# A change to a kernel

A Trainium2 kernel in raw Bass. Each change is traced through the code before it is run; then its result is given, and at the end why.

## The inputs

From the reference program:

~~~python
kernel_name = 'mk_seq_postln_d1_jaxref_r4_10acc4'
_drawn_inputs = setup_inputs
def setup_inputs(seed: int=0):
    np.random.seed(seed)
    _w = jnp.asarray
    def _L0_attn_setup():
        import jax, jax.numpy as jnp
        import numpy as np
        D_MODEL = 256
        D_STATE = 16
        D_CONV = 4
        EXPAND = 2
        D_INNER = EXPAND * D_MODEL
        DT_RANK = D_MODEL // 16
        BATCH = 4
        SEQ = 512
        key = jax.random.key(seed)
        ks = jax.random.split(key, 9)
        s = lambda k, shape, sc: jax.random.normal(k, shape, jnp.float32) * sc
        x = s(ks[0], (BATCH, SEQ, D_MODEL), 1.0)
        W_in = s(ks[1], (2 * D_INNER, D_MODEL), D_MODEL ** (-0.5))
        conv_w = s(ks[2], (D_INNER, D_CONV), D_CONV ** (-0.5))
        conv_b = s(ks[3], (D_INNER,), 0.02)
        W_xproj = s(ks[4], (DT_RANK + 2 * D_STATE, D_INNER), D_INNER ** (-0.5))
        W_dt = s(ks[5], (D_INNER, DT_RANK), DT_RANK ** (-0.5))
        b_dt = jax.random.uniform(ks[6], (D_INNER,), jnp.float32, -4.0, -1.0)
        A_log = jnp.log(jnp.tile(jnp.arange(1, D_STATE + 1, dtype=jnp.float32), (D_INNER, 1)))
        D_skip = jnp.ones((D_INNER,), jnp.float32)
        W_out = s(ks[7], (D_MODEL, D_INNER), D_INNER ** (-0.5))
        return dict(x=x, W_in=W_in, conv_w=conv_w, conv_b=conv_b, W_xproj=W_xproj, W_dt=W_dt, b_dt=b_dt, A_log=A_log, D_skip=D_skip, W_out=W_out)
    _L0_attn_in = _L0_attn_setup()
    def _L0_ffn_setup():
        import jax, jax.numpy as jnp
        import numpy as np
        DIM = 256
        HIDDEN = 768
        SCALE = 1.0 / 127.0
        def _dequant(w_int, dtype):
            return w_int.astype(dtype) * jnp.asarray(SCALE, dtype)
        key = jax.random.key(seed)
        k_x, k_g, k_u, k_d = jax.random.split(key, 4)
        x = jax.random.normal(k_x, (4, 512, DIM), dtype=jnp.float32)
        w_gate = jax.random.randint(k_g, (HIDDEN, DIM), -127, 128, dtype=jnp.int32)
        w_up = jax.random.randint(k_u, (HIDDEN, DIM), -127, 128, dtype=jnp.int32)
        w_down = jax.random.randint(k_d, (DIM, HIDDEN), -127, 128, dtype=jnp.int32)
        return {'x': x, 'w_gate': w_gate, 'w_up': w_up, 'w_down': w_down}
    _L0_ffn_in = _L0_ffn_setup()
    _d = {'L0_attn_x': _L0_attn_in['x'], 'L0_attn_W_in': _L0_attn_in['W_in'], 'L0_attn_conv_w': _L0_attn_in['conv_w'], 'L0_attn_conv_b': _L0_attn_in['conv_b'], 'L0_attn_W_xproj': _L0_attn_in['W_xproj'], 'L0_attn_W_dt': _L0_attn_in['W_dt'], 'L0_attn_b_dt': _L0_attn_in['b_dt'], 'L0_attn_A_log': _L0_attn_in['A_log'], 'L0_attn_D_skip': _L0_attn_in['D_skip'], 'L0_attn_W_out': _L0_attn_in['W_out'], 'L0_ffn_w_gate': _L0_ffn_in['w_gate'], 'L0_ffn_w_up': _L0_ffn_in['w_up'], 'L0_ffn_w_down': _L0_ffn_in['w_down']}
    _x0 = _d['L0_attn_x']
    _d['L0_attn_x'] = jax.random.normal(jax.random.fold_in(jax.random.key(seed), 1), (8, 1024, 256), dtype=_x0.dtype)
    del _x0
    return _d
def setup_inputs(seed=0):
    import zlib
    import numpy as np
    out = dict(_drawn_inputs(seed))
    spreads = {'L0_attn_D_skip': (1.0, 0.2)}
    factors = {'L0_attn_conv_b': 4.852}
    for name, (base, spread) in spreads.items():
        noise = np.random.default_rng([zlib.crc32(name.encode()), seed]).standard_normal(out[name].shape)
        drawn = base * np.exp(spread * noise) if base else spread * noise
        out[name] = jnp.asarray(drawn.astype(out[name].dtype))
    for name, factor in factors.items():
        out[name] = (out[name] * factor).astype(out[name].dtype)
    return out
~~~

## The kernel

This version passes the check below.

~~~python
from contextlib import ExitStack
import concourse.bass as bass
from concourse import mybir
P = 128
T = 512
TB = T // P
TS = 32
DM = 256
DI = 512
CB = DI // P
N = 16
R = 16
KW = 4
HD = 768
HB = HD // P
DH = DM // P
EPS = 1e-5
QUADS = CB * N // 4
STEPS = CB * N
EXP_LN_SET = "natural_log_exp_and_others"
ALU = mybir.AluOpType
ACT = mybir.ActivationFunctionType
F32 = mybir.dt.float32
I32 = mybir.dt.int32
PE_SIDE = {
    (0, 0): [("xi", 0)], (0, 1): [("gT", 0)], (0, 2): [("xi", 1)], (0, 3): [("gT", 1)],
    (1, 0): [("xi", 2)], (1, 1): [("gT", 2)], (1, 2): [("xi", 3)], (1, 3): [("gT", 3)],
    (2, 0): [("z", 0)], (2, 1): [("out", 0)], (2, 3): [("z", 1)],
    (3, 0): [("out", 1)], (3, 1): [("z", 2)], (3, 3): [("z", 3)],
    (4, 0): [("out", 2)], (4, 2): [("out", 3)], (5, 1): [("xproj", 0)],
    (5, 3): [("x1T", 0)], (6, 0): [("dt", 0)], (6, 1): [("dt", 1), ("x1T", 1)],
    (6, 2): [("dt", 2)], (6, 3): [("dt", 3)],
    (7, 1): [("gate", 0)], (7, 3): [("up", 0)], (8, 1): [("gate", 1)], (8, 3): [("up", 1)],
    (9, 1): [("gate", 2)], (9, 3): [("up", 2)], (10, 1): [("gate", 3)], (10, 3): [("up", 3)],
    (11, 1): [("gate", 4)], (11, 3): [("up", 4)], (12, 1): [("gate", 5)], (12, 3): [("up", 5)],
    (13, 2): [("down", 0)], (14, 0): [("down", 1)], (14, 2): [("down", 2)], (15, 1): [("down", 3)],
}
ACT_SIDE = {
    (0, 1): [("xi", 0)], (0, 2): [("gT", 0)], (0, 3): [("xi", 1)],
    (1, 0): [("gT", 1)], (1, 1): [("xi", 2)], (1, 2): [("gT", 2)], (1, 3): [("xi", 3)],
    (2, 0): [("gT", 3)], (2, 1): [("z", 0)], (3, 0): [("z", 1)], (3, 2): [("z", 2)],
    (4, 0): [("z", 3)],
    (5, 2): [("xproj", 0)], (6, 0): [("x1T", 0)], (6, 2): [("x1T", 1)],
    (7, 2): [("tanh", 0)], (8, 2): [("tanh", 1)], (9, 2): [("tanh", 2)], (10, 2): [("tanh", 3)],
    (11, 2): [("tanh", 4)], (12, 2): [("tanh", 5)],
    (13, 0): [("log", 0)], (14, 2): [("log", 1)],
}
SILU_QUAD = 4
SILU_ORDER = [
    ("side", 0), ("decay", 0), ("hT", 0), ("decay", 1), ("hT", 1), ("side", 1), ("decay", 2), ("side", 2),
    ("decay", 3), ("side", 3),
    ("u", 0), ("u", 1), ("hT", 2), ("u", 2), ("u", 3), ("hT", 3), ("sz", 0), ("sz", 1), ("hT", 4),
    ("sz", 2), ("sz", 3), ("decay", 4), ("side", 4), ("decay", 5), ("hT", 5), ("side", 5),
    ("decay", 6), ("hT", 6), ("side", 6), ("decay", 7), ("hT", 7), ("side", 7),
]
DVE_SIDE = {
    (0, 0): [("dt_half", 1)], (0, 2): [("conv", 0, 0)], (0, 3): [("conv", 0, 1)],
    (1, 0): [("conv", 1, 0), ("gate_y", 3)],
    (1, 1): [("conv", 1, 1)],
    (1, 2): [("norm2", 0), ("conv", 2, 0)], (1, 3): [("conv", 2, 1)],
    (2, 0): [("conv", 3, 0)], (2, 1): [("conv", 3, 1)], (2, 3): [("r1", 0)],
    (3, 1): [("r1", 1)], (4, 1): [("r1", 2)], (4, 3): [("r1", 3)], (5, 0): [("norm1", 0)],
    (5, 1): [("gate_y", 0)], (6, 1): [("xb", 0)], (6, 2): [("xb", 1)],
    (6, 3): [("xb", 2)], (7, 0): [("xb", 3)], (7, 1): [("min", 0)],
    (7, 3): [("gs", 0)], (8, 1): [("hid", 0)], (8, 3): [("gs", 1)], (9, 1): [("gate_y", 1), ("hid", 1)],
    (9, 3): [("gs", 2)], (10, 1): [("hid", 2)], (10, 3): [("gs", 3)], (11, 1): [("hid", 3)],
    (11, 3): [("gs", 4)], (12, 1): [("hid", 4)], (12, 3): [("gs", 5)], (13, 1): [("hid", 5), ("gate_y", 2)],
    (13, 3): [("dt_half", 0), ("min", 1)],
    (14, 0): [("r2", 0)], (14, 2): [("r2", 1)], (15, 0): [("r2", 2)], (15, 2): [("r2", 3)],
}
class Chunk:
    def __init__(self, row, half):
        self.row, self.half = row, half
    def __add__(self, d):
        return Chunk(self.row, self.half + d)
    @property
    def parity(self):
        return self.half % 2
    def count(self, per, i):
        return self.row * (2 * per) + (self.half * per + i)
    def tokens(self):
        return self.row * (2 * T) + self.half * T
def wait(eng, sem, value):
    if not isinstance(value, int) or value > 0:
        eng.wait_ge(sem, value)
def decay_bank(parity, i):
    return (i + parity) % 3
def decay_before(parity, i):
    if i >= 3:
        return i - 3
    bank = decay_bank(parity, i)
    return max(j for j in range(STEPS) if decay_bank(1 - parity, j) == bank) - STEPS
def mamba_ffn(nc, x, xT, W_inT, conv_w, conv_b, W_xT, W_dtT, b_dt, A_log, D_skip, W_outT,
              w_gT, w_uT, w_dT, out):
    ROWS = x.shape[0] // (2 * T)
    bc_dram = nc.dram_tensor("bc_scratch", [2 * N, T], F32, kind="Internal").ap()
    with ExitStack() as ctx:
        def sb(name, shape, dt=F32):
            return ctx.enter_context(nc.sbuf_tensor(name, shape, dt))
        def pb(name):
            return ctx.enter_context(nc.psum_tensor(name, [P, 512], F32))
        def sem(name):
            return ctx.enter_context(nc.semaphore(name))
        w_in = sb("w_in", [P, DH, 2 * DI])
        w_x = sb("w_x", [P, CB, R + 2 * N])
        w_dt = sb("w_dt", [R, DI])
        w_out = sb("w_out", [P, CB, DM])
        w_g = sb("w_g", [P, DH, HD])
        w_u = sb("w_u", [P, DH, HD])
        w_d = sb("w_d", [P, HB, DM])
        cw = sb("cw", [P, CB, KW])
        cbias = sb("cbias", [P, CB])
        bdt = sb("bdt", [P, CB])
        dsk = sb("dsk", [P, CB])
        a_neg = sb("a_neg", [P, CB, N])
        ident = sb("ident", [P, P])
        diag_d = sb("diag_d", [P, CB, P])
        of_token = sb("of_token", [P, TS])
        half_neg = sb("half_neg", [P, TB])
        eps = sb("eps", [P, TB])
        spare = sb("spare", [P, 1])
        xt = sb("xt", [P, 2, DH, T])
        res = sb("res", [P, TB, DM])
        xi = sb("xi", [P, 2, KW - 1 + T])
        hist = sb("hist", [P, CB, KW - 1])
        acc = sb("acc", [P, CB, T])
        u = sb("u", [P, 2, CB, T])
        dt = sb("dt", [P, CB, T])
        dtu = sb("dtu", [P, CB, T])
        sz = sb("sz", [P, TB, DI])
        b_all = sb("b_all", [P, N, T])
        c_col = sb("c_col", [P, 4, N])
        diag_c = sb("diag_c", [P, 4, N, TS])
        dbl = sb("dbl", [R + 2 * N, T])
        drive = sb("drive", [P, 4, 2, T])
        h = sb("h", [P, 2, T, 4])
        state = sb("state", [P, STEPS])
        hT = sb("hT", [P, 4, T])
        yg = sb("yg", [P, TB, DI])
        hid = sb("hid", [P, HB, T])
        stats = sb("stats", [P, 2, TB, 6])
        mv = sb("mv", [P, 2, TB, 2])
        var = sb("var", [P, 2, TB])
        rstd = sb("rstd", [P, 2, TB])
        decay = [pb(f"decay{i}") for i in range(3)]
        tp = [pb(f"tp{i}") for i in range(2)]
        yb = pb("yb")
        bx = pb("bx")
        by = pb("by")
        l_w = sem("l_w"); l_xt = [sem("l_xt0"), sem("l_xt1")]; l_res = sem("l_res")
        st_bc = sem("st_bc"); l_c = sem("l_c"); l_b = [sem(f"l_b{g}") for g in range(4)]
        st_out = sem("st_out")
        p_t = sem("p_t"); p_y = sem("p_y"); p_xi = sem("p_xi"); p_z = sem("p_z"); p_x = sem("p_x")
        p_dt = sem("p_dt"); p_gT = sem("p_gT"); p_out = sem("p_out"); p_x1T = sem("p_x1T")
        p_gate = sem("p_gate"); p_up = sem("p_up"); p_down = sem("p_down")
        a_da = sem("a_da"); a_ev = sem("a_ev"); a_xi = sem("a_xi"); a_u = sem("a_u"); a_z = sem("a_z")
        a_sz = sem("a_sz"); a_dbl = sem("a_dbl"); a_e = sem("a_e"); a_ln = sem("a_ln")
        a_gT = sem("a_gT"); a_x1T = sem("a_x1T"); a_th = sem("a_th"); a_set = sem("a_set")
        v_h = sem("v_h"); v_st = sem("v_st"); v_yg = sem("v_yg"); v_conv = sem("v_conv")
        v_xb = sem("v_xb"); v_mn = sem("v_mn"); v_dt = sem("v_dt"); v_dtu = sem("v_dtu")
        v_r1 = sem("v_r1"); v_s1 = sem("v_s1"); v_x1 = sem("v_x1"); v_gs = sem("v_gs")
        v_hid = sem("v_hid"); v_r2 = sem("v_r2"); v_s2 = sem("v_s2"); v_o = sem("v_o")
        v_set = sem("v_set")
        g_set = sem("g_set"); g_dr = sem("g_dr"); g_dc = sem("g_dc")
        g_n = [sem("g_n1"), sem("g_n2")]
        loads = [
            (w_in[:, :, :], W_inT.rearrange("(a p) n -> p a n", p=P)),
            (w_x[:, :, :], W_xT.rearrange("(a p) n -> p a n", p=P)),
            (w_dt[:, :], W_dtT),
            (w_out[:, :, :], W_outT.rearrange("(a p) n -> p a n", p=P)),
            (w_g[:, :, :].bitcast(I32), w_gT.rearrange("(a p) n -> p a n", p=P)),
            (w_u[:, :, :].bitcast(I32), w_uT.rearrange("(a p) n -> p a n", p=P)),
            (w_d[:, :, :].bitcast(I32), w_dT.rearrange("(a p) n -> p a n", p=P)),
            (cw[:, :, :], conv_w.rearrange("(a p) n -> p a n", p=P)),
            (cbias[:, :], conv_b),
            (bdt[:, :], b_dt),
            (dsk[:, :], D_skip),
            (a_neg[:, :, :], A_log.rearrange("(a p) n -> p a n", p=P)),
        ]
        ALL_LOADED = 16 * len(loads)
        SETUP_V = 8
        block = ctx.enter_context(nc.Block())
        @block.sync
        def _(eng):
            def load_xt(k):
                eng.dma_start(xt[:, k.parity, :, :],
                              xT[:, bass.ds(k.tokens(), T)].rearrange("(a p) t -> p a t", p=P))\
                   .then_inc(l_xt[k.parity], 16)
            def spread_bc(k):
                wait(eng, a_dbl, k.count(1, 1))
                eng.dma_start(bc_dram, dbl[R:R + 2 * N, :]).then_inc(st_bc, 16)
                wait(eng, st_bc, k.count(16, 16))
                for n in range(N):
                    g, s = n // 4, n % 4
                    eng.dma_start(c_col[s:P - 3 + s:4, g, :], bc_dram[N + n, :].rearrange("(b t) -> t b", t=TS),
                                  allow_slow_non_contiguous=True).then_inc(l_c, 16)
            def load_b(g):
                src = bc_dram[4 * g:4 * g + 4, :].rearrange("(o n) t -> o n t", o=1)
                eng.dma_start(b_all[:, 4 * g:4 * g + 4, :], src.to_broadcast([P, 4, T]))\
                   .then_inc(l_b[g], 16)
            def store(k):
                wait(eng, v_o, k.count(4, 4))
                eng.dma_start(out[bass.ds(k.tokens(), T), :].rearrange("(a p) d -> p a d", p=P),
                              res[:, :, :]).then_inc(st_out, 16)
            def load_res(k):
                wait(eng, st_out, k.count(16, 0))
                eng.dma_start(res[:, :, :],
                              x[bass.ds(k.tokens(), T), :].rearrange("(a p) d -> p a d", p=P))\
                   .then_inc(l_res, 16)
            def chunk(k, tail, head, more, late=True):
                if late:
                    store(k + -2)
                if tail:
                    load_res(k + -1)
                if head:
                    spread_bc(k + 1)
                if more:
                    if tail:
                        wait(eng, p_up, k.count(6, 0))
                    else:
                        wait(eng, p_z, k.count(4, 4))
                    load_xt(k + 2)
                if head:
                    for g in range(4):
                        wait(eng, g_dr, k.count(32, 24 + 2 * g + 2))
                        load_b(g)
            for dst, src in loads:
                eng.dma_start(dst, src).then_inc(l_w, 16)
            load_xt(Chunk(0, 0))
            load_xt(Chunk(0, 1))
            spread_bc(Chunk(0, 0))
            for g in range(4):
                load_b(g)
            for half in range(2):
                chunk(Chunk(0, half), half == 1, True, True, False)
            with eng.Fori(1, ROWS - 1) as row:
                for half in range(2):
                    chunk(Chunk(row, half), True, True, True)
            for half in range(2):
                chunk(Chunk(ROWS - 1, half), True, half == 0, False)
            kl = Chunk(ROWS - 1, 1)
            store(kl + -1)
            load_res(kl)
            store(kl)
            eng.wait_ge(st_out, 2 * ROWS * 16)
        @block.gpsimd
        def _(eng):
            def drive_unit(k, j):
                cb, n = j // 8, 2 * (j % 8)
                wait(eng, v_h, k.count(STEPS, 2 * (j - 4) + 2))
                if cb == 0 and n % 4 == 0:
                    wait(eng, l_b[n // 4], k.count(16, 16))
                if j % 16 == 0:
                    wait(eng, v_dtu, k.count(2, j // 16 + 1))
                src = dtu[:, cb, :].rearrange("p (o t) -> p o t", o=1).to_broadcast([P, 2, T])
                nc.gpsimd.tensor_tensor(drive[:, j % 4, :, :], src, b_all[:, n:n + 2, :],
                                        ALU.mult).then_inc(g_dr, 1)
            def diagonals(k, g):
                if g == 0:
                    wait(eng, l_c, k.count(16 * N, 16 * N))
                wait(eng, p_y, k.count(64, -64 + 4 * (12 + g) + 4))
                mask = of_token[:, :].rearrange("p (o t) -> p o t", o=1).to_broadcast([P, N, TS])
                col = c_col[:, g, :].rearrange("p (b o) -> p b o", o=1).to_broadcast([P, N, TS])
                nc.gpsimd.tensor_tensor(diag_c[:, g, :, :], mask, col, ALU.mult).then_inc(g_dc, 1)
            def inverse_std(k, norm):
                wait(eng, (v_s1, v_s2)[norm], k.count(8, 8))
                nc.gpsimd.tensor_tensor(var[:, norm, :], mv[:, norm, :, 1], eps[:, :], ALU.add)\
                  .then_inc(g_n[norm], 1)
                eng.wait_ge(g_n[norm], k.count(2, 1))
                nc.gpsimd.tensor_tensor(rstd[:, norm, :], var[:, norm, :], half_neg[:, :], ALU.pow)\
                  .then_inc(g_n[norm], 1)
            def chunk(k, tail, head, late=True):
                for q in range(QUADS):
                    drive_unit(k, 2 * q)
                    drive_unit(k, 2 * q + 1)
                    if q == 1 and late:
                        inverse_std(k + -2, 1)
                    if q == 4 and tail:
                        inverse_std(k + -1, 0)
                    if q in (0, 1):
                        diagonals(k, q + 2)
                    if q in (14, 15) and head:
                        diagonals(k + 1, q - 14)
            nc.gpsimd.memset(ident[:, :], 0.0).then_inc(g_set, 1)
            nc.gpsimd.memset(half_neg[:, :], -0.5).then_inc(g_set, 1)
            nc.gpsimd.memset(eps[:, :], EPS).then_inc(g_set, 1)
            nc.gpsimd.memset(of_token[:, :], 1.0).then_inc(g_set, 1)
            eng.wait_ge(g_set, 4)
            nc.gpsimd.affine_select(out=ident[:, :], in_=ident[:, :], compare_op=ALU.not_equal, fill=1.0,
                                    base=0, pattern=[[-1, P]], channel_multiplier=1).then_inc(g_set, 1)
            eng.wait_ge(g_set, 5)
            for base, sign in ((0, 1), (3, -1)):
                nc.gpsimd.affine_select(out=of_token[:, :], in_=of_token[:, :], compare_op=ALU.is_ge,
                                        fill=0.0, base=base, pattern=[[-4 * sign, TS]],
                                        channel_multiplier=sign).then_inc(g_set, 1)
                eng.wait_ge(g_set, 6 if sign > 0 else 7)
            diagonals(Chunk(0, 0), 0)
            diagonals(Chunk(0, 0), 1)
            for half in range(2):
                chunk(Chunk(0, half), half == 1, True, False)
            with eng.Fori(1, ROWS - 1) as row:
                for half in range(2):
                    chunk(Chunk(row, half), True, True)
            for half in range(2):
                chunk(Chunk(ROWS - 1, half), True, half == 0)
            inverse_std(Chunk(ROWS - 1, 0), 1)
            inverse_std(Chunk(ROWS - 1, 1), 0)
            inverse_std(Chunk(ROWS - 1, 1), 1)
        @block.scalar
        def _(eng):
            act = nc.scalar.activation
            def decay_step(k, i):
                cb, n = i // N, i % N
                wait(eng, v_h, k.count(STEPS, decay_before(k.parity, i) + 1))
                if i % 32 == 0:
                    wait(eng, v_dt, k.count(2, i // 32 + 1))
                act(decay[decay_bank(k.parity, i)][:, :], dt[:, cb, :], ACT.Exp,
                    scale=a_neg[:, cb, n:n + 1]).then_inc(a_da, 1)
            def evacuate(k, g):
                wait(eng, p_t, k.count(64, g + 1))
                wait(eng, p_y, k.count(64, g - 3))
                act(hT[:, g % 4, :], tp[g % 2][:, :], ACT.Copy).then_inc(a_ev, 1)
            def copy_xi(k, cb):
                wait(eng, p_xi, k.count(4, cb + 1))
                if cb >= 2:
                    wait(eng, v_conv, k.count(24, 6 * (cb - 1)))
                else:
                    wait(eng, v_dt, k.count(2, 0))
                act(xi[:, cb % 2, KW - 1:], bx[:, :], ACT.Copy).then_inc(a_xi, 1)
            def copy_z(k, tb):
                wait(eng, p_z, k.count(4, tb + 1))
                wait(eng, v_yg, k.count(4, 0))
                act(sz[:, tb, :], bx[:, :], ACT.Copy).then_inc(a_z, 1)
            def silu_u(k, cb):
                wait(eng, v_conv, k.count(24, 6 * (cb + 1)))
                wait(eng, p_y, k.count(64, -64))
                act(u[:, k.parity, cb, :], acc[:, cb, :], ACT.Silu).then_inc(a_u, 1)
            def silu_z(k, tb):
                eng.wait_ge(a_z, k.count(4, tb + 1))
                act(sz[:, tb, :], sz[:, tb, :], ACT.Silu).then_inc(a_sz, 1)
            def copy_dbl(k):
                wait(eng, p_x, k.count(1, 1))
                wait(eng, st_bc, k.count(16, 0))
                act(dbl[:, :], bx[0:R + 2 * N, :], ACT.Copy).then_inc(a_dbl, 1)
            def softplus_log(k, half):
                tmp = xi[:, :, 0:T]
                wait(eng, v_mn, k.count(2, half + 1))
                act(tmp, tmp, ACT.Exp).then_inc(a_e, 1)
                eng.wait_ge(a_e, k.count(2, half + 1))
                act(tmp, tmp, ACT.Ln, bias=1.0).then_inc(a_ln, 1)
            def copy_gT(k, cb):
                wait(eng, p_gT, k.count(4, cb + 1))
                act(hid[:, cb, :], by[:, :], ACT.Copy).then_inc(a_gT, 1)
            def copy_x1T(k, dh):
                wait(eng, p_x1T, k.count(2, dh + 1))
                act(xt[:, (k.parity + 1) % 2, dh, :], by[:, :], ACT.Copy).then_inc(a_x1T, 1)
            def tanh_gate(k, m):
                wait(eng, p_gate, k.count(6, m + 1))
                act(hid[:, m, :], bx[:, :], ACT.Tanh, scale=0.5).then_inc(a_th, 1)
            def side(k, q, j, tail, head):
                for what, i in ACT_SIDE.get((q, j), []):
                    if what == "xi" and head:
                        copy_xi(k + 1, i)
                    if what == "z":
                        copy_z(k, i)
                    if what == "xproj" and head:
                        copy_dbl(k + 1)
                    if what == "log" and head:
                        if i == 0:
                            nc.scalar.preload_act_table_set(EXP_LN_SET)
                        softplus_log(k + 1, i)
                    if what == "gT" and tail:
                        copy_gT(k + -1, i)
                    if what == "x1T" and tail:
                        copy_x1T(k + -1, i)
                    if what == "tanh" and tail:
                        tanh_gate(k + -1, i)
            def decays(k, q, j, head):
                i = 4 * q + 2 + j
                if i < STEPS:
                    decay_step(k, i)
                elif head:
                    decay_step(k + 1, i - STEPS)
            def evacuations(k, q, j, first):
                if q >= 1:
                    evacuate(k, 4 * (q - 1) + j)
                elif not first:
                    evacuate(k + -1, 60 + j)
            def silu_quads(k, q, tail, head):
                for step in SILU_ORDER:
                    what, i = step
                    if what == "decay":
                        decays(k, q + i // 4, i % 4, head)
                    if what == "hT":
                        evacuations(k, q + i // 4, i % 4, False)
                    if what == "side":
                        side(k, q + i // 4, i % 4, tail, head)
                    if what == "u" and head:
                        silu_u(k + 1, i)
                    if what == "sz":
                        silu_z(k, i)
            def chunk(k, tail, head, first=False):
                q = 0
                while q < QUADS:
                    if q == SILU_QUAD:
                        silu_quads(k, q, tail, head)
                        q += 2
                        continue
                    for j in range(4):
                        decays(k, q, j, head)
                        evacuations(k, q, j, first)
                        side(k, q, j, tail, head)
                    q += 1
            eng.wait_ge(l_w, ALL_LOADED)
            act(a_neg[:, :, :], a_neg[:, :, :], ACT.Exp).then_inc(a_set, 1)
            k0 = Chunk(0, 0)
            for cb in range(CB):
                copy_xi(k0, cb)
            for cb in range(CB):
                silu_u(k0, cb)
            copy_dbl(k0)
            nc.scalar.preload_act_table_set(EXP_LN_SET)
            for half in range(2):
                softplus_log(k0, half)
            eng.wait_ge(v_set, SETUP_V)
            decay_step(k0, 0)
            decay_step(k0, 1)
            for half in range(2):
                chunk(Chunk(0, half), half == 1, True, half == 0)
            with eng.Fori(1, ROWS - 1) as row:
                for half in range(2):
                    chunk(Chunk(row, half), True, True)
            for half in range(2):
                chunk(Chunk(ROWS - 1, half), True, half == 0)
            kl = Chunk(ROWS - 1, 1)
            for g in range(60, 64):
                evacuate(kl, g)
            for cb in range(CB):
                copy_gT(kl, cb)
            for dh in range(DH):
                copy_x1T(kl, dh)
            for m in range(HB):
                tanh_gate(kl, m)
        @block.vector
        def _(eng):
            tt, ts, stt = nc.vector.tensor_tensor, nc.vector.tensor_scalar, nc.vector.scalar_tensor_tensor
            def scan(k, i):
                q = i // 4
                wait(eng, a_da, k.count(STEPS, i + 1))
                if i % 2 == 0:
                    wait(eng, g_dr, k.count(32, i // 2 + 1))
                if i % 4 == 0:
                    wait(eng, p_t, k.count(64, 4 * (q - 1)))
                start = 0.0
                if k.parity:
                    start = state[:, i:i + 1]
                    if i == 0:
                        eng.wait_ge(v_st, k.count(QUADS // 2, QUADS // 2))
                elif i % 4 == 0 and q >= 2:
                    eng.wait_ge(v_st, k.count(QUADS // 2, q - 1))
                nc.vector.tensor_tensor_scan(h[:, q % 2, :, i % 4], decay[decay_bank(k.parity, i)][:, :],
                                             drive[:, (i // 2) % 4, i % 2, :], start, ALU.mult, ALU.add)\
                  .then_inc(v_h, 1)
            def save_state(k, q):
                eng.wait_ge(v_h, k.count(STEPS, 4 * q + 4))
                nc.vector.tensor_copy(state[:, 4 * q:4 * q + 4], h[:, q % 2, T - 1, :]).then_inc(v_st, 1)
            def gate_y(k, cb):
                wait(eng, p_y, k.count(64, 16 * (cb + 1)))
                if cb == 0:
                    wait(eng, a_sz, k.count(4, 4))
                    wait(eng, p_gT, k.count(4, 0))
                cols = slice(cb * P, (cb + 1) * P)
                tt(yg[:, :, cols], yb[:, :].rearrange("p (a c) -> p a c", c=P), sz[:, :, cols], ALU.mult)\
                    .then_inc(v_yg, 1)
            def conv(k, cb, part):
                s = cb % 2
                done = 6 * cb
                if part == 0:
                    wait(eng, v_conv, k.count(24, done))
                    wait(eng, v_dtu, k.count(2, 0))
                    if k.parity:
                        nc.vector.tensor_copy(xi[:, s, 0:KW - 1], hist[:, cb, :]).then_inc(v_conv, 1)
                    else:
                        nc.vector.memset(xi[:, s, 0:KW - 1], 0.0).then_inc(v_conv, 1)
                    wait(eng, a_xi, k.count(4, cb + 1))
                    wait(eng, a_u, k.count(4, 0))
                    eng.wait_ge(v_conv, k.count(24, done + 1))
                    nc.vector.tensor_copy(hist[:, cb, :], xi[:, s, T:T + KW - 1])\
                      .then_inc(v_conv, 1)
                    ts(acc[:, cb, :], xi[:, s, 3:3 + T], cw[:, cb, 3:4], cbias[:, cb:cb + 1],
                       ALU.mult, ALU.add).then_inc(v_conv, 1)
                    taps = (2,)
                else:
                    taps = (1, 0)
                for tap in taps:
                    eng.wait_ge(v_conv, k.count(24, done + 5 - tap))
                    stt(acc[:, cb, :], xi[:, s, tap:tap + T], cw[:, cb, tap:tap + 1], acc[:, cb, :],
                        ALU.mult, ALU.add).then_inc(v_conv, 1)
            def add_bias(k, cb):
                wait(eng, p_dt, k.count(4, cb + 1))
                if cb == 0:
                    wait(eng, a_u, k.count(4, 4))
                ts(acc[:, cb, :], bx[:, :], bdt[:, cb:cb + 1], None, ALU.add).then_inc(v_xb, 1)
            def clamp(k, half):
                eng.wait_ge(v_xb, k.count(4, 2 * half + 2))
                if half == 1:
                    eng.wait_ge(v_dt, k.count(2, 1))
                else:
                    eng.wait_ge(v_conv, k.count(24, 24))
                ts(xi[:, :, 0:T], acc[:, 2 * half:2 * half + 2, :], 40.0, None, ALU.min).then_inc(v_mn, 1)
            def dt_half(k, half):
                two = slice(2 * half, 2 * half + 2)
                wait(eng, a_ln, k.count(2, half + 1))
                wait(eng, a_da, k.count(STEPS, -STEPS + 32 * (half + 1)))
                tt(dt[:, two, :], acc[:, two, :], xi[:, :, 0:T], ALU.max).then_inc(v_dt, 1)
                eng.wait_ge(v_dt, k.count(2, half + 1))
                wait(eng, a_u, k.count(4, 4))
                wait(eng, g_dr, k.count(32, -32 + 16 * (half + 1)))
                tt(dtu[:, two, :], dt[:, two, :], u[:, k.parity, two, :], ALU.mult).then_inc(v_dtu, 1)
            def add_and_stats(k, tb, norm, ready, bank, done, stat):
                wait(eng, ready, k.count(4, tb + 1))
                if norm == 0 and tb == 0:
                    wait(eng, l_res, k.count(16, 16))
                tt(res[:, tb, :], bank[:, 0:DM], res[:, tb, :], ALU.add).then_inc(done, 1)
                eng.wait_ge(done, k.count(4, tb + 1))
                nc.vector.bn_stats(stats[:, norm, tb, :], res[:, tb, :]).then_inc(stat, 1)
                eng.wait_ge(stat, k.count(8, 2 * tb + 1))
                nc.vector.memset(spare[:, :], 0.0)
                nc.vector.bn_aggr(mv[:, norm, tb, :], stats[:, norm, tb, :]).then_inc(stat, 1)
            def normalise(k, norm, done):
                wait(eng, g_n[norm], k.count(2, 2))
                for tb in range(TB):
                    ts(res[:, tb, :], res[:, tb, :], mv[:, norm, tb, 0:1], rstd[:, norm, tb:tb + 1],
                       ALU.subtract, ALU.mult).then_inc(done, 1)
            def gate_silu(k, m):
                wait(eng, a_th, k.count(6, m + 1))
                stt(hid[:, m, :], hid[:, m, :], 1.0, bx[:, :], ALU.add, ALU.mult).then_inc(v_gs, 1)
            def hidden(k, m):
                wait(eng, p_up, k.count(6, m + 1))
                eng.wait_ge(v_gs, k.count(6, m + 1))
                tt(hid[:, m, :], by[:, :], hid[:, m, :], ALU.mult).then_inc(v_hid, 1)
            def side(k, q, j, tail, head, first, late):
                for what, i, *part in DVE_SIDE.get((q, j), []):
                    if what == "dt_half":
                        if i == 1:
                            dt_half(k, 1)
                        elif head:
                            dt_half(k + 1, 0)
                    if what == "conv" and head:
                        conv(k + 1, i, part[0])
                    if what == "gate_y":
                        if i < 3:
                            gate_y(k, i)
                        elif not first:
                            gate_y(k + -1, 3)
                    if what == "xb" and head:
                        add_bias(k + 1, i)
                    if what == "min" and head:
                        clamp(k + 1, i)
                    if what == "r1" and tail:
                        add_and_stats(k + -1, i, 0, p_out, by, v_r1, v_s1)
                    if what == "norm1" and tail:
                        normalise(k + -1, 0, v_x1)
                    if what == "gs" and tail:
                        gate_silu(k + -1, i)
                    if what == "hid" and tail:
                        hidden(k + -1, i)
                    if what == "r2" and tail:
                        add_and_stats(k + -1, i, 1, p_down, (by, bx)[i % 2], v_r2, v_s2)
                    if what == "norm2" and late:
                        normalise(k + -2, 1, v_o)
            def chunk(k, tail, head, first=False, late=True):
                for q in range(QUADS):
                    for j in range(4):
                        scan(k, 4 * q + j)
                        side(k, q, j, tail, head, first, late)
                    if not k.parity:
                        save_state(k, q)
            eng.wait_ge(l_w, ALL_LOADED)
            for w, s in ((w_g, 1.0 / 127.0), (w_u, 1.0 / 127.0)):
                ts(w[:, :, :], w[:, :, :].bitcast(I32), s, None, ALU.mult).then_inc(v_set, 1)
            ts(w_d[:, :, :], w_d[:, :, :].bitcast(I32), 1.0 / 127.0, 0.5, ALU.mult, ALU.mult)\
                .then_inc(v_set, 1)
            eng.wait_ge(g_set, 5)
            for cb in range(CB):
                ts(diag_d[:, cb, :], ident[:, :], dsk[:, cb:cb + 1], None, ALU.mult).then_inc(v_set, 1)
            eng.wait_ge(a_set, 1)
            ts(a_neg[:, :, :], a_neg[:, :, :], -1.0, None, ALU.mult).then_inc(v_set, 1)
            k0 = Chunk(0, 0)
            for cb in range(CB):
                conv(k0, cb, 0)
                conv(k0, cb, 1)
            for cb in range(CB):
                add_bias(k0, cb)
            clamp(k0, 0)
            dt_half(k0, 0)
            clamp(k0, 1)
            for half in range(2):
                chunk(Chunk(0, half), half == 1, True, half == 0, False)
            with eng.Fori(1, ROWS - 1) as row:
                for half in range(2):
                    chunk(Chunk(row, half), True, True)
            for half in range(2):
                chunk(Chunk(ROWS - 1, half), True, half == 0)
            kl = Chunk(ROWS - 1, 1)
            normalise(kl + -1, 1, v_o)
            gate_y(kl, 3)
            for tb in range(TB):
                add_and_stats(kl, tb, 0, p_out, by, v_r1, v_s1)
            normalise(kl, 0, v_x1)
            for m in range(HB):
                gate_silu(kl, m)
                hidden(kl, m)
            for tb in range(TB):
                add_and_stats(kl, tb, 1, p_down, (by, bx)[tb % 2], v_r2, v_s2)
            normalise(kl, 1, v_o)
        @block.tensor
        def _(eng):
            mm = nc.tensor.matmul
            def transposes(k, g):
                q, f = g // 4, g % 4
                if f == 0:
                    wait(eng, v_h, k.count(STEPS, 4 * q + 4))
                wait(eng, a_ev, k.count(64, g - 1))
                for b in range(4):
                    t0 = (4 * f + b) * TS
                    last = nc.tensor.transpose(tp[g % 2][:, b * P:(b + 1) * P],
                                               h[:, q % 2, t0:t0 + TS, :].rearrange("p t s -> p (t s)"), ident[:, :])
                last.then_inc(p_t, 1)
            def skip_term(k, cb):
                wait(eng, v_yg, k.count(4, cb))
                wait(eng, a_u, k.count(4, 4))
                for tb in range(TB):
                    mm(yb[:, tb * P:(tb + 1) * P], u[:, k.parity, cb, tb * P:(tb + 1) * P],
                       diag_d[:, cb, :], start=tb == 0, stop=False, skip_group_check=True)
            def sum_states(k, g):
                q, f = g // 4, g % 4
                if g % 16 == 0:
                    skip_term(k, g // 16)
                if g < 16 and f == 0:
                    wait(eng, g_dc, k.count(4, q + 1))
                wait(eng, a_ev, k.count(64, g + 1))
                for b in range(4):
                    last = mm(yb[b * TS:(b + 1) * TS, f * P:(f + 1) * P], diag_c[:, q % 4, 4 * f + b, :],
                              hT[:, g % 4, b * P:(b + 1) * P], start=False, stop=q % 4 == 3,
                              skip_group_check=True)
                last.then_inc(p_y, 1)
            def product(bank, pairs, done):
                for i, (lhsT, rhs) in enumerate(pairs):
                    last = mm(bank, lhsT, rhs, start=i == 0, stop=i == len(pairs) - 1)
                last.then_inc(done, 1)
            def in_xi(k, cb, tail_before):
                if cb == 0:
                    wait(eng, l_xt[k.parity], k.row * 16 + (k.half // 2 + 1) * 16)
                    if tail_before:
                        wait(eng, v_r2, k.count(4, -8))
                    else:
                        wait(eng, v_xb, k.count(4, 0))
                else:
                    wait(eng, a_xi, k.count(4, cb))
                product(bx[:, :], [(w_in[:, d, cb * P:(cb + 1) * P], xt[:, k.parity, d, :])
                                   for d in range(DH)], p_xi)
            def in_z(k, tb, head):
                if tb == 0 and head:
                    wait(eng, a_xi, k.count(4, 8))
                if tb == 0 and not head:
                    wait(eng, v_r2, k.count(4, -4))
                if tb > 0:
                    wait(eng, a_z, k.count(4, tb))
                product(bx[:, :], [(xt[:, k.parity, d, tb * P:(tb + 1) * P], w_in[:, d, DI:2 * DI])
                                   for d in range(DH)], p_z)
            def x_proj(k, z_before):
                wait(eng, a_z, z_before)
                wait(eng, a_xi, k.count(4, 4))
                wait(eng, a_u, k.count(4, 4))
                product(bx[0:R + 2 * N, :], [(w_x[:, c, :], u[:, k.parity, c, :]) for c in range(CB)], p_x)
            def dt_proj(k, cb):
                if cb == 0:
                    wait(eng, a_dbl, k.count(1, 1))
                else:
                    wait(eng, v_xb, k.count(4, cb))
                product(bx[:, :], [(w_dt[:, cb * P:(cb + 1) * P], dbl[0:R, :])], p_dt)
            def turn_gated(k, cb):
                wait(eng, v_yg, k.count(4, cb + 1))
                if cb == 0:
                    wait(eng, v_r2, k.count(4, -1))
                else:
                    wait(eng, a_gT, k.count(4, cb))
                for tb in range(TB):
                    last = nc.tensor.transpose(by[:, tb * P:(tb + 1) * P],
                                               yg[:, tb, cb * P:(cb + 1) * P], ident[:, :])
                last.then_inc(p_gT, 1)
            def out_proj(k, tb):
                if tb == 0:
                    wait(eng, a_gT, k.count(4, 4))
                else:
                    wait(eng, v_r1, k.count(4, tb))
                product(by[:, 0:DM], [(hid[:, c, tb * P:(tb + 1) * P], w_out[:, c, :])
                                      for c in range(CB)], p_out)
            def turn_x1(k, dh):
                if dh == 0:
                    wait(eng, v_x1, k.count(4, 4))
                else:
                    wait(eng, a_x1T, k.count(2, 1))
                for tb in range(TB):
                    last = nc.tensor.transpose(by[:, tb * P:(tb + 1) * P],
                                               res[:, tb, dh * P:(dh + 1) * P], ident[:, :])
                last.then_inc(p_x1T, 1)
            def gate_up(k, m, weight, bank, done):
                x1 = xt[:, (k.parity + 1) % 2, :, :]
                product(bank[:, :], [(weight[:, d, m * P:(m + 1) * P], x1[:, d, :])
                                     for d in range(DH)], done)
            def gate(k, m, before):
                if m == 0:
                    wait(eng, a_x1T, k.count(2, 2))
                    wait(eng, *before)
                else:
                    wait(eng, v_gs, k.count(6, m))
                gate_up(k, m, w_g, bx, p_gate)
            def up(k, m):
                if m == 0:
                    wait(eng, a_x1T, k.count(2, 2))
                else:
                    wait(eng, v_hid, k.count(6, m))
                gate_up(k, m, w_u, by, p_up)
            def down(k, tb):
                if tb < 2:
                    wait(eng, v_hid, k.count(6, 6))
                else:
                    wait(eng, v_r2, k.count(4, tb - 1))
                product((by, bx)[tb % 2][:, 0:DM], [(hid[:, m, tb * P:(tb + 1) * P], w_d[:, m, :])
                                                    for m in range(HB)], p_down)
            def side(k, q, j, tail, head, tail_before):
                for what, i in PE_SIDE.get((q, j), []):
                    if what == "xi" and head:
                        in_xi(k + 1, i, tail_before)
                    if what == "z":
                        in_z(k, i, head)
                    if what == "xproj" and head:
                        x_proj(k + 1, k.count(4, 4))
                    if what == "dt" and head:
                        dt_proj(k + 1, i)
                    if what == "gT" and tail:
                        turn_gated(k + -1, i)
                    if what == "out" and tail:
                        out_proj(k + -1, i)
                    if what == "x1T" and tail:
                        turn_x1(k + -1, i)
                    if what == "gate" and tail:
                        gate(k + -1, i, (v_xb, (k + 1).count(4, 4)) if head else (a_z, k.count(4, 4)))
                    if what == "up" and tail:
                        up(k + -1, i)
                    if what == "down" and tail:
                        down(k + -1, i)
            def chunk(k, tail, head, first=False, second=False):
                for q in range(QUADS):
                    for j in range(4):
                        g = 4 * (q - 1) + j
                        if g >= 0:
                            transposes(k, g)
                        elif not first:
                            transposes(k + -1, 64 + g)
                        side(k, q, j, tail, head, not (first or second))
                        if g >= 1:
                            sum_states(k, g - 1)
                        elif not first:
                            sum_states(k + -1, 63 + g)
            eng.wait_ge(l_w, ALL_LOADED)
            eng.wait_ge(g_set, 5)
            eng.wait_ge(v_set, SETUP_V)
            k0 = Chunk(0, 0)
            for cb in range(CB):
                in_xi(k0, cb, False)
            x_proj(k0, 0)
            for cb in range(CB):
                dt_proj(k0, cb)
            for half in range(2):
                chunk(Chunk(0, half), half == 1, True, half == 0, half == 1)
            with eng.Fori(1, ROWS - 1) as row:
                for half in range(2):
                    chunk(Chunk(row, half), True, True)
            for half in range(2):
                chunk(Chunk(ROWS - 1, half), True, half == 0)
            kl = Chunk(ROWS - 1, 1)
            for g in range(60, 64):
                transposes(kl, g)
                sum_states(kl, g - 1)
            sum_states(kl, 63)
            for cb in range(CB):
                turn_gated(kl, cb)
            for tb in range(TB):
                out_proj(kl, tb)
            for dh in range(DH):
                turn_x1(kl, dh)
            for m in range(HB):
                gate(kl, m, (v_r2, kl.count(4, 0)))
                up(kl, m)
            for tb in range(TB):
                down(kl, tb)
def kernel(L0_attn_x, L0_attn_W_in, L0_attn_conv_w, L0_attn_conv_b, L0_attn_W_xproj, L0_attn_W_dt,
           L0_attn_b_dt, L0_attn_A_log, L0_attn_D_skip, L0_attn_W_out, L0_ffn_w_gate, L0_ffn_w_up,
           L0_ffn_w_down):
    import numpy as np
    import concourse.bacc as bacc
    from concourse.bass_utils import run_bass_kernel_spmd
    def columns(v):
        return np.asarray(v).reshape(-1, P).T
    x = np.ascontiguousarray(L0_attn_x).reshape(-1, DM)
    arrays = {
        "x": x, "xT": x.T, "W_inT": L0_attn_W_in.T, "conv_w": L0_attn_conv_w, "conv_b": columns(L0_attn_conv_b),
        "W_xT": L0_attn_W_xproj.T, "W_dtT": L0_attn_W_dt.T, "b_dt": columns(L0_attn_b_dt), "A_log": L0_attn_A_log,
        "D_skip": columns(L0_attn_D_skip), "W_outT": L0_attn_W_out.T, "w_gT": L0_ffn_w_gate.T,
        "w_uT": L0_ffn_w_up.T, "w_dT": L0_ffn_w_down.T,
    }
    arrays = {f"in_{k}": np.ascontiguousarray(v) for k, v in arrays.items()}
    nc = bacc.Bacc("TRN2", target_bir_lowering=False, num_devices=1)
    args = [nc.dram_tensor(k, v.shape, mybir.dt.from_np(v.dtype), kind="ExternalInput").ap()
            for k, v in arrays.items()]
    out = nc.dram_tensor("out", x.shape, F32, kind="ExternalOutput").ap()
    mamba_ffn(nc, *args, out)
    got = run_bass_kernel_spmd(nc, [arrays], core_ids=[0]).results[0]["out"]
    return got.reshape(L0_attn_x.shape)
~~~

## The check

Each version is built for the chip and then run in the instruction-level simulator with its race detector on. The run must end, and the outputs must be finite and agree with the reference within bounds. A version can fail by a data race, a semaphore race, a deadlock, NaN or inf, wrong values, a read of memory that it has not written, or a refusal by the build. The simulator fills memory that was never written with NaN and refuses most reads of bytes that still belong to an earlier tile.

## Change 1, to the kernel above

~~~diff
--- before.py
+++ after.py
@@ -4,6 +4,7 @@
 P = 128
 T = 512
 TB = T // P
+G = 32
 TS = 32
 DM = 256
 DI = 512
@@ -103,7 +104,7 @@
             return ctx.enter_context(nc.semaphore(name))
         w_in = sb("w_in", [P, DH, 2 * DI])
         w_x = sb("w_x", [P, CB, R + 2 * N])
-        w_dt = sb("w_dt", [R, DI])
+        w_dt = sb("w_dt", [P, DI])
         w_out = sb("w_out", [P, CB, DM])
         w_g = sb("w_g", [P, DH, HD])
         w_u = sb("w_u", [P, DH, HD])
@@ -131,7 +132,7 @@
         b_all = sb("b_all", [P, N, T])
         c_col = sb("c_col", [P, 4, N])
         diag_c = sb("diag_c", [P, 4, N, TS])
-        dbl = sb("dbl", [R + 2 * N, T])
+        dbl = sb("dbl", [P, 2, P])
         drive = sb("drive", [P, 4, 2, T])
         h = sb("h", [P, 2, T, 4])
         state = sb("state", [P, STEPS])
@@ -166,7 +167,7 @@
         loads = [
             (w_in[:, :, :], W_inT.rearrange("(a p) n -> p a n", p=P)),
             (w_x[:, :, :], W_xT.rearrange("(a p) n -> p a n", p=P)),
-            (w_dt[:, :], W_dtT),
+            *[(w_dt[G * b:G * b + R, :], W_dtT) for b in range(TB)],
             (w_out[:, :, :], W_outT.rearrange("(a p) n -> p a n", p=P)),
             (w_g[:, :, :].bitcast(I32), w_gT.rearrange("(a p) n -> p a n", p=P)),
             (w_u[:, :, :].bitcast(I32), w_uT.rearrange("(a p) n -> p a n", p=P)),
@@ -188,7 +189,8 @@
                    .then_inc(l_xt[k.parity], 16)
             def spread_bc(k):
                 wait(eng, a_dbl, k.count(1, 1))
-                eng.dma_start(bc_dram, dbl[R:R + 2 * N, :]).then_inc(st_bc, 16)
+                eng.dma_start(bc_dram.rearrange("n (b t) -> b n t", b=TB),
+                              dbl[:, 1, :].rearrange("(b n) t -> b n t", b=TB)).then_inc(st_bc, 16)
                 wait(eng, st_bc, k.count(16, 16))
                 for n in range(N):
                     g, s = n // 4, n % 4
@@ -341,7 +343,7 @@
             def copy_dbl(k):
                 wait(eng, p_x, k.count(1, 1))
                 wait(eng, st_bc, k.count(16, 0))
-                act(dbl[:, :], bx[0:R + 2 * N, :], ACT.Copy).then_inc(a_dbl, 1)
+                act(dbl[:, :, :].rearrange("p a t -> p (a t)"), bx[:, 0:2 * P], ACT.Copy).then_inc(a_dbl, 1)
             def softplus_log(k, half):
                 tmp = xi[:, :, 0:T]
                 wait(eng, v_mn, k.count(2, half + 1))
@@ -673,13 +675,23 @@
                 wait(eng, a_z, z_before)
                 wait(eng, a_xi, k.count(4, 4))
                 wait(eng, a_u, k.count(4, 4))
-                product(bx[0:R + 2 * N, :], [(w_x[:, c, :], u[:, k.parity, c, :]) for c in range(CB)], p_x)
+                for part, rows in enumerate((slice(0, G), slice(R, R + 2 * N))):
+                    for c in range(CB):
+                        for b in range(TB):
+                            last = mm(bx[b * G:(b + 1) * G, part * P:(part + 1) * P], w_x[:, c, rows],
+                                      u[:, k.parity, c, b * P:(b + 1) * P], start=c == 0, stop=c == CB - 1)
+                last.then_inc(p_x, 1)
             def dt_proj(k, cb):
                 if cb == 0:
                     wait(eng, a_dbl, k.count(1, 1))
                 else:
                     wait(eng, v_xb, k.count(4, cb))
-                product(bx[:, :], [(w_dt[:, cb * P:(cb + 1) * P], dbl[0:R, :])], p_dt)
+                for b in range(TB):
+                    for c in range(P // G):
+                        last = mm(bx[c * G:(c + 1) * G, b * P:(b + 1) * P],
+                                  w_dt[b * G:b * G + R, cb * P + c * G:cb * P + (c + 1) * G],
+                                  dbl[b * G:b * G + R, 0, :], start=True, stop=True)
+                last.then_inc(p_dt, 1)
             def turn_gated(k, cb):
                 wait(eng, v_yg, k.count(4, cb + 1))
                 if cb == 0:
~~~

### Trace

1. The hunks, in order.
- `G = 32` is a new constant.
- `w_dt` grows from `[R, DI]` to `[P, DI]`.
- `dbl` becomes `[P, 2, P]` instead of `[48, 512]`.
- `loads` carries four copies of `W_dtT`, at partitions 0, 32, 64 and 96, on `l_w`.
- `spread_bc` stores `dbl[:, 1, :]` to `bc_dram` through two rearranged views, on `st_bc`.
- `copy_dbl` copies `bx[:, 0:256]` into all of `dbl`, on `a_dbl`.
- `x_proj` issues 32 matmuls into bank `bx`, on `p_x`.
- `dt_proj` issues 16 matmuls into bank `bx`, on `p_dt`.

2. Constants and space. `G` is defined before use, and no other name `G` appears. `w_dt` keeps 512 × 4 = 2048 bytes per partition. `dbl` falls from 2048 to 256 × 4 = 1024 bytes. The total does not grow.

3. Loads. Is the count of `l_w` still right? `loads` now has 11 + 4 = 15 entries, and `ALL_LOADED = 16 * len(loads)` gives 240. The scalar, vector and tensor engines wait for that name, so the count follows. Partitions 16 to 31 of each group in `w_dt` are never written. `dt_proj` reads `w_dt[b * G:b * G + R, ...]`, that is 0–15, 32–47, 64–79 and 96–111, each written by its own load. No unwritten weight is read.

4. `x_proj` shapes. For part 0, `rows` is 0–31: the 16 dt rows plus 16 B rows that nobody uses. For part 1, `rows` is 16–47: the B and C rows, within the 48 columns of `w_x`. At b = 0, part 0, the output is `bx[0:32, 0:128]`, from K = 128, M = 32 and tokens 0–127. At b = 2, part 1, it is `bx[64:96, 128:256]` from tokens 256–383. At the last trip, b = 3, part 1, c = 3, it is `bx[96:128, 128:256]`. All shapes agree.

5. `x_proj` accumulation. Does the second part's `start` spoil the first? At part 0, c = 0, the four starts fall in four different quadrants, so none clears another's bits. Every part 0 group has its `stop` at c = 3 before part 1 begins. The part 1 start clears the bits of bank × quadrant; the Trainium skill's PSUM page says bits and not data are cleared, so columns 0–127 keep their sums. All these matmuls use the full 128 rows, so they share one row tile and differ only in column tile, which the same page allows in one bank. This closes.

6. `copy_dbl`. It reads `bx[:, 0:256]`, 128 partitions × 256 columns, all written by 4 column tiles × 2 parts before `p_x`. The increment is on the last matmul, and matmuls complete in program order. The output is all 1024 bytes per partition of `dbl`. The earlier store is closed by `wait(eng, st_bc, k.count(16, 0))`. The earlier `dt_proj` reads precede this `x_proj` on the tensor queue, so `p_x` covers them.

7. `spread_bc` values. `dbl[32*b + n, 1, t]` holds B/C row n at token 128b + t. The destination view `n (b t) -> b n t` has the same meaning, so on a flat reading of the indices the scratch is right and `c_col` and `load_b` get what they had.

8. The same store, as an access pattern. `dbl[:, 1, :].rearrange("(b n) t -> b n t", b=TB)` gives dim 0 = 4 steps of 32 partitions, dim 1 = 32 steps of one partition, dim 2 = 128 elements. Does a later dim step partitions? Dim 1 does. The skill's DMA page says such a pattern builds and runs, but the partition is taken from dim 0 only and later steps run along the same partition's row. Then n = 1 would be read 256 elements further on, past `dbl`'s 256-element row and in neighbouring bytes. This is a hazard; whether the simulator reads the view flat or as the chip does is not settled by the printed lines.

9. `dt_proj` values. At cb = 0, b = 0, c = 0: `w_dt[0:16, 0:32]` against `dbl[0:16, 0, :]` gives `bx[0:32, 0:128]`. At b = 1, c = 2: `w_dt[32:48, 64:96]` against `dbl[32:48, 0, :]` gives `bx[64:96, 128:256]`. At the last trip, b = 3, c = 3, it gives `bx[96:128, 384:512]`. The 16 outputs tile the bank exactly, each is a single start-and-stop matmul, and operands start at 0, 32, 64 or 96. Numerically it equals the old product.

10. `dt_proj` concurrency. Which tiles of the array do these use? The row tile comes from where `w_dt` and `dbl` start, 32b; the column tile from where the output starts, 32c. So b chooses among four row tiles, and all 16 matmuls write the one bank `bx`. After (b = 0, c = 3) the queue issues (b = 1, c = 0), which writes quadrant 0 of `bx`, just as (b = 0, c = 0) did a few matmuls earlier, from a different row tile.

11. Does anything separate them? There is no wait between the matmuls inside the two loops; only `last.then_inc(p_dt, 1)` follows. The skill's TensorE page says that matmuls in different row groups run concurrently, starting about 4 ns apart while each lasts far longer. Its PSUM page says different row tiles must not access the same bank at once, that software must keep them apart, and that two such writes into one bank × quadrant raise `PSUM_COLLISION` at 4 or more fp32 columns. Here each writes 128 columns. Queue order does not close this: it orders completion, while the overlap in flight remains. The old single K = 16 product had only row tile 0.

12. Handover to the vector engine. `add_bias` waits `p_dt`, incremented once per `cb`, and `dt_proj` of the next `cb` waits `v_xb`; the read side is unchanged and ordered.

13. Weighing. Loads, space, `x_proj` and `copy_dbl` hold. Two places do not: the row tiles that share bank `bx` in `dt_proj`, on every call including the prologue's, and the partition-stepping view in `spread_bc`. The first rests on lines certain on every schedule, with no wait between the writers, and is a PSUM bank conflict. The second would show as foreign bytes or wrong values if modelled. The forecast is a bank conflict in `dt_proj`, with doubt over how strictly each hazard is checked.

Verdict before the run: it fails with a data race (chance of passing: 23 in 100).

### Result

The version was refused by the build.

~~~text
AssertionError: Cannot rearrange SBTensorHandle or PSumTensorHandle across different partitions
  line 832, in kernel: mamba_ffn(nc, *args, out)
  line 184, in mamba_ffn: @block.sync
  line 233, in _: spread_bc(Chunk(0, 0))
  line 193, in spread_bc: dbl[:, 1, :].rearrange("(b n) t -> b n t", b=TB)).then_inc(st_bc, 16)
~~~

## Trying a fix

Step 8's partition-stepping view is the refused line 193, reached from line 233. A repair needs four stores, each on one 32-partition block, and `st_bc` counts of 64. Steps 10 and 11 leave another fault: `dt_proj` row tiles share `bx`, so each `b` must wait for its predecessor.

~~~diff
--- before.py
+++ after.py
@@ -190,7 +190,8 @@
             def spread_bc(k):
                 wait(eng, a_dbl, k.count(1, 1))
-                eng.dma_start(bc_dram.rearrange("n (b t) -> b n t", b=TB),
-                              dbl[:, 1, :].rearrange("(b n) t -> b n t", b=TB)).then_inc(st_bc, 16)
-                wait(eng, st_bc, k.count(16, 16))
+                for b in range(TB):
+                    eng.dma_start(bc_dram[:, b * P:(b + 1) * P],
+                                  dbl[b * G:(b + 1) * G, 1, :]).then_inc(st_bc, 16)
+                wait(eng, st_bc, k.count(16 * TB, 16 * TB))
                 for n in range(N):
                     g, s = n // 4, n % 4
@@ -343,5 +344,5 @@
             def copy_dbl(k):
                 wait(eng, p_x, k.count(1, 1))
-                wait(eng, st_bc, k.count(16, 0))
+                wait(eng, st_bc, k.count(16 * TB, 0))
                 act(dbl[:, :, :].rearrange("p a t -> p (a t)"), bx[:, 0:2 * P], ACT.Copy).then_inc(a_dbl, 1)
             def softplus_log(k, half):
@@ -500,5 +501,5 @@
                         ALU.mult, ALU.add).then_inc(v_conv, 1)
             def add_bias(k, cb):
-                wait(eng, p_dt, k.count(4, cb + 1))
+                wait(eng, p_dt, k.count(CB * TB, TB * (cb + 1)))
                 if cb == 0:
                     wait(eng, a_u, k.count(4, 4))
@@ -688,9 +689,11 @@
                     wait(eng, v_xb, k.count(4, cb))
                 for b in range(TB):
+                    if b > 0:
+                        wait(eng, p_dt, k.count(CB * TB, TB * cb + b))
                     for c in range(P // G):
                         last = mm(bx[c * G:(c + 1) * G, b * P:(b + 1) * P],
                                   w_dt[b * G:b * G + R, cb * P + c * G:cb * P + (c + 1) * G],
                                   dbl[b * G:b * G + R, 0, :], start=True, stop=True)
-                last.then_inc(p_dt, 1)
+                    last.then_inc(p_dt, 1)
             def turn_gated(k, cb):
                 wait(eng, v_yg, k.count(4, cb + 1))
~~~

Each store now pairs a plain [32, 128] SBUF slice with a [32, 128] DRAM slice, so no view crosses partitions. Both `st_bc` waits count 64 per chunk. `p_dt` rises 16 per chunk, and every writer and `add_bias` follow that count. The remaining risk is the build's or simulator's handling of the interleaved column groups in `x_proj` and of 16-row operands at partition 96; neither was reached before. Passing is more likely than not. Chance of passing: 77 in 100.

The patched version passed the check.

The run confirms that the build accepts the four slice stores and that the `st_bc` and `p_dt` counts hold in the simulator; the patched version was not run on a chip. It cures the refusal. The waits in `dt_proj` give up the overlap of row tiles, and no run tested them alone. "every writer and `add_bias` follow that count" is false: the `b = 0` matmuls wait for `a_dbl` or `v_xb`.

## Why change 1 failed

The message gives the deciding rule: `rearrange` on an SBUF or PSUM handle may not go across partitions, and `"(b n) t -> b n t"` splits the partition axis of `dbl`. Before the change the store read `dbl[R:R + 2 * N, :]`, 32 consecutive partitions with no view. The Trainium skill's DMA page says that such a view builds and runs but mis-addresses; on building, the page and this message disagree. The destination view is on a DRAM tensor, and the message does not concern it.

On a chip. The build refuses this version, so no program exists and nothing reaches a chip.

The trace in hindsight. Step 8 found the line and asked the right question, "Does a later dim step partitions?". It then took over the page's "builds and runs" and weighed only how the bytes would be read. Whether `rearrange` accepts the view at all was never asked. The printed code gave a sign: every rearranged SBUF or PSUM operand of the passing kernel keeps `p` as its own first axis, as in `"p (o t) -> p o t"`, and `"(a p) n -> p a n"` stands only on DRAM tensors.

Step 7 checked the view by flat indices only. Step 13 ranked the `dt_proj` row tiles first, although a refusal while `spread_bc` is being built comes before any run.

The bank conflict of steps 10 and 11 was never run without the added waits, so no result shows whether the check would report it. The patched version keeps the four row tiles, but each `b > 0` waits until the matmuls of the previous `b` have completed. The column tiles within one `b` share a row tile and may still overlap.

To carry over. When a change spreads data over partition groups, check every `rearrange` on an SBUF or PSUM handle for a view across partitions, such as a split of the partition axis: this builder refuses it, while a split of the first axis of a DRAM tensor stands in the passing code.
